# A change to a kernel

A Trainium2 kernel in raw Bass. Each change is traced through the code before it is run; then its result is given, and at the end why.

## The inputs

The reference program's inputs, by name, type and shape:

~~~text
x: float32 [6250, 256]
src: int32 [200000]
dst: int32 [200000]
edge_weight: float32 [200000]
L0_gnn_ln6_g: float32 [256]
L0_gnn_ln6_b: float32 [256]
L0_gnn_W6: float32 [256, 256]
L0_gnn_b6: float32 [256]
L0_gnn_ln7_g: float32 [256]
L0_gnn_ln7_b: float32 [256]
L0_gnn_W7: float32 [256, 256]
L0_gnn_b7: float32 [256]
L0_gnn_Wp: float32 [256, 256]
L0_gnn_bp: float32 [256]
L0_mix_Wq: float32 [256, 256]
L0_mix_Wk: float32 [256, 256]
L0_mix_Wv: float32 [256, 256]
L0_mix_Wm: float32 [256, 256]
L0_mix_W1: float32 [512, 512]
L0_mix_W2: float32 [512, 256]
L0_mix_g1: float32 [256]
L0_mix_b1: float32 [256]
L0_mix_g2: float32 [256]
L0_mix_b2: float32 [256]
L0_ffn_Wg: float32 [256, 8]
L0_ffn_bg: float32 [8]
L0_ffn_W1: float32 [8, 256, 512]
L0_ffn_b1: float32 [8, 512]
L0_ffn_W2: float32 [8, 512, 256]
L0_ffn_b2: float32 [8, 256]
~~~

## The kernel

This version passes the check below. Parts that the changes do not touch are left out, as marked.

~~~python
from contextlib import ExitStack
import numpy as np
import concourse.bass as bass
from concourse import mybir
ALU = mybir.AluOpType
ACT = mybir.ActivationFunctionType
AX = mybir.AxisListType
F32 = mybir.dt.float32
I32 = mybir.dt.int32
P = 128
N_NODES, N_EDGES, D = 6250, 200000, 256
KB = D // P
W = -(-N_NODES // P)
NCH = -(-N_EDGES // P)
U = 4
PIECES = 8
STATIC = U * PIECES
GSLOTS = 16
SSLOTS = 8
NCOL = -(-(NCH + STATIC + 2 * U) // 8) * 8
RB = -(-NCH // P)
REST_FROM = NCOL
HEADS, HD = 8, 32
HPB = P // HD
NE, HID = 8, 512
HBLK = HID // P
EPS = 1e-5
ATT_EPS = 1e-6
DEGU = 8
DEG_STEPS = -(-NCH // DEGU)
DEG_STEPS += DEG_STEPS % 2
RSQRT_BITS = 0x5F3759DF
NEWTON = 3
LN_LINKS = 5 + 3 * NEWTON
WEIGHT_LOADS = 20
N_CONSTS = 15
assert W % 2 == 1 and DEG_STEPS * DEGU <= NCOL
class Chain:
    def __init__(self, eng, sem, per, turn):
        self.eng, self.sem, self.per, self.turn, self.n = eng, sem, per, turn, 0
    def link(self, ins):
        self.n += 1
        ins.then_inc(self.sem, 1)
        self.eng.wait_ge(self.sem, self.turn * self.per + self.n)
def gps_kernel(nc, x, src_cols, dst_cols, ew_cols, dst_rows, vecs, W6T, W7T, WpT, Wq, Wk, Wv, Wm, W1, W2,
               ln_cols, mix_cols, Wg, bg, eW1, eb1, eW2, eb2, out):
    with ExitStack() as ctx:
        def sb(name, shape, dt=F32):
            return ctx.enter_context(nc.sbuf_tensor(name, shape, dt))
        sems = {}
        class Sems:
            def __getitem__(self, name):
                if name not in sems:
                    sems[name] = ctx.enter_context(nc.semaphore(name))
                return sems[name]
        s = Sems()
        dve_, act_, pe_, pool_, sp_ = nc.vector, nc.scalar, nc.tensor, nc.gpsimd, nc.sync
        xn_d = nc.dram_tensor("xn_d", [(W + 1) * P, D], F32).ap()
        h1_d = nc.dram_tensor("h1_d", [(W + 1) * P, D], F32).ap()
        h2_d = nc.dram_tensor("h2_d", [(W + 2) * P, D], F32).ap()
        x1_d = nc.dram_tensor("x1_d", [(W + 1) * P, D], F32).ap()
        r_d = nc.dram_tensor("r_d", [(W + 1) * P, D], F32).ap()
        def rows(table, block):
            return table[bass.ds(block * P, P), :]
        ident = sb("ident", [P, P])
        ones_row = sb("ones_row", [1, P])
        zero_tile = sb("zero_tile", [P, D])
        iota_p = sb("iota_p", [P, P])
        iota_w = sb("iota_w", [P, W])
        win_first = sb("win_first", [P, W])
        chunk_id = sb("chunk_id", [P, RB])
        headmask = sb("headmask", [P, HPB])
        lowtri = sb("lowtri", [P, NE, NE])
        valid = sb("valid", [P, W])
        src1 = sb("src1", [P, NCOL], I32)
        src2 = sb("src2", [P, NCOL], I32)
        dst_f = sb("dst_f", [P, NCOL])
        ew = sb("ew", [P, NCOL])
        w6 = sb("w6", [P, KB, D]); w7 = sb("w7", [P, KB, D]); wp = sb("wp", [P, KB, D])
# ... lines 80 to 86 left out
        wg = sb("wg", [P, KB, NE]); bgr = sb("bgr", [P, NE])
        ew1 = sb("ew1", [P, NE, KB, HID]); ew2 = sb("ew2", [P, NE, HBLK, D])
        eb1c = sb("eb1c", [P, NE, HBLK]); eb2r = sb("eb2r", [NE, D])
        tab = sb("tab", [1, 7, W], I32)
        dis = sb("dis", [P, W + 1])
        idx_s = sb("idx_s", [P, GSLOTS], I32); idx_r = sb("idx_r", [P, U], I32)
        gs = sb("gs", [P, GSLOTS, D]); gr = sb("gr", [P, U, D])
        ss = sb("ss", [P, SSLOTS, P]); sr = sb("sr", [P, U, P])
        iw = sb("iw", [P, P])
        hself = sb("hself", [P, D])
        kvx = sb("kvx", [P, KB, P + HPB])
# ... lines 98 to 104 left out
        hT = [sb(f"hT{i}", [P, HBLK, P]) for i in range(2)]
# ... lines 106 to 110 left out
        bank = [ctx.enter_context(nc.psum_tensor(f"bank{i}", [P, 512], F32)) for i in range(8)]
        def half(b, n=P):
            return bank[b][:, 0:KB * n].rearrange("p (k n) -> p k n", k=KB)
        acc = bank[0][:, 0:D]
        def wide(b):
            return bank[b][:, 0:D]
# ... lines 117 to 125 left out
        dst_i = flat_e2[:, 2 * NCOL:3 * NCOL].bitcast(I32)
# ... lines 127 to 137 left out
        rg = flat_e1[0:1, at + 4 * W:at + 10 * W].rearrange("p (a w) -> p a w", w=W)
        rg_i = flat_e1[0:1, at + 10 * W:at + 12 * W].bitcast(I32).rearrange("p (a w) -> p a w", w=W)
        cmin = flat_e1[:, at + 12 * W:at + 12 * W + RB]
        cmax = flat_e1[:, at + 12 * W + RB:at + 12 * W + 2 * RB]
        assert at + 12 * W + 2 * RB <= NE * KB * HID and 4 * NCOL <= NE * HBLK * D
        assert 2 * RB * P <= GSLOTS * D
        block = ctx.enter_context(nc.Block())
        def window_table(eng, layer, w):
            lo = eng.value_load(tab[0:1, 0, bass.ds(w, 1)], min_val=0, max_val=NCH)
            end = eng.value_load(tab[0:1, 1, bass.ds(w, 1)], min_val=STATIC + 1, max_val=NCOL - U + 1)
            off = eng.value_load(tab[0:1, 2 + layer, bass.ds(w, 1)], min_val=0, max_val=(2 * W + 1) * NCOL)
            return lo, end, off
        def rest_table(eng, layer, w):
            n = eng.value_load(tab[0:1, 4, bass.ds(w, 1)], min_val=U, max_val=NCOL)
            base = eng.value_load(tab[0:1, 5 + layer, bass.ds(w, 1)], min_val=0, max_val=2 * W * NCOL)
            return n, base
        def rest_first(eng, lo):
            return lo + STATIC
        @block.sync
        def _(sp):
            for dst_t, src_t in ((dst_i, dst_cols), (ew[:, :], ew_cols), (src1[:, :], src_cols)):
                sp.dma_start(dst_t, src_t).then_inc(s["edges_in"], 16)
            sp.dma_start(drow_i, dst_rows).then_inc(s["rows_in"], 16)
            for i in range(2):
# ... lines 162 to 176 left out
                n += 6
            assert n == WEIGHT_LOADS
            sp.wait_ge(s["consts"], N_CONSTS)
            for table, b in ((xn_d, W), (h1_d, W), (h2_d, W + 1), (x1_d, W), (r_d, 0)):
                sp.dma_start(rows(table, b), zero_tile[:, :]).then_inc(s["blank_out"], 16)
            def tile(t, b, p):
                r0 = sp.snap(t * P) if not isinstance(t, int) else t * P
                r1 = sp.snap((t + 2) * P) if not isinstance(t, int) else (t + 2) * P
                sp.wait_ge(s["xn_done"], t + 1)
                sp.dma_start(xn_d[bass.ds(r0, P), :], t_b[b][:, :]).then_inc(s[f"xn_out{b}"], 16)
                sp.dma_start(t_a[b][:, :], x[bass.ds(r1, P), :]).then_inc(s[f"x_in{b}"], 16)
                sp.wait_ge(s["h1_done"], t + 1)
                sp.dma_start(h1_d[bass.ds(r0, P), :], u4[:, :]).then_inc(s["h1_out"], 16)
            tile(0, 0, 0)
            with sp.Fori(0, (W - 1) // 2) as p:
                tile(2 * p + 1, 1, p)
                tile(2 * p + 2, 0, p + 1)
            sp.wait_ge(s["blank_out"], 16 * 5)
            sp.wait_ge(s["kv_acc"], W)
            sp.wait_ge(s["h1_out"], 16 * W)
            for b in range(2):
                sp.wait_ge(s[f"xn_out{b}"], 16 * ((W + 1 - b) // 2))
            sp.sem_inc(s["table1"], 1)
            sp.dma_start(hself[:, :], rows(h1_d, 0)).then_inc(s["self_in"], 16)
            sp.dma_start(u1[:, :], rows(xn_d, 0)).then_inc(s["xn_in"], 16)
            for e in range(NE):
                sp.dma_start(ew1[:, e, :, :], eW1[e].rearrange("(k p) n -> p k n", p=P)).then_inc(s["experts_in"], 16)
                sp.dma_start(ew2[:, e, :, :], eW2[e].rearrange("(k p) n -> p k n", p=P)).then_inc(s["experts_in"], 16)
            with sp.Fori(0, W) as w:
                here, after = sp.snap(w * P), sp.snap((w + 1) * P)
                sp.wait_ge(s["self_used"], w + 1)
                sp.dma_start(hself[:, :], h1_d[bass.ds(after, P), :]).then_inc(s["self_in"], 16)
                sp.wait_ge(s["r_done"], w)
                sp.dma_start(u2[:, :], x[bass.ds(here, P), :]).then_inc(s["x_again"], 16)
                sp.wait_ge(s["h2_done"], w + 1)
# ... lines 212 to 250 left out
        def _(pool):
            c = s["consts"]
            n = 0
            def const(ins):
                nonlocal n
                n += 1
                ins.then_inc(c, 1)
# ... lines 258 to 262 left out
            const(pool.memset(lowtri[:, :, :], 1.0))
            const(pool.iota(iota_p[:, :], [[1, P]], channel_multiplier=0, allow_small_or_imprecise_dtypes=True))
            const(pool.iota(iota_w[:, :], [[1, W]], channel_multiplier=0, allow_small_or_imprecise_dtypes=True))
            const(pool.iota(win_first[:, :], [[P, W]], channel_multiplier=0, allow_small_or_imprecise_dtypes=True))
            const(pool.iota(chunk_id[:, :], [[P, RB]], channel_multiplier=1, allow_small_or_imprecise_dtypes=True))
            pool.wait_ge(c, n)
            const(pool.affine_select(out=ident[:, :], in_=ident[:, :], compare_op=ALU.not_equal, fill=1.0, base=0,
# ... lines 270 to 287 left out
                pool.sem_inc(s["pool_gate"], 1)
                pool.tensor_tensor(oh_win[b], oh_win[b], wts, ALU.mult).then_inc(s["oh_win"], 1)
            with pool.Fori(0, DEG_STEPS // 2) as p:
                deg_step(2 * p, 0)
                deg_step(2 * p + 1, 1)
            def gathers(layer, table, src):
                pool.wait_ge(s[f"table{layer + 1}"], 1)
                pool.wait_ge(s["tab_set"], 7)
                with pool.Fori(0, W) as w:
                    lo, end, off = window_table(pool, layer, w)
                    v = layer * W * STATIC + w * STATIC
                    for n in range(STATIC):
                        slot = n % GSLOTS
                        if n % U == 0:
                            pool.wait_ge(s["main_used"], v + n + U)
                            pool.sem_inc(s["pool_gate"], 1)
                            pool.tensor_copy(idx_s[:, slot:slot + U], src[:, bass.ds(lo + n, U)]).then_inc(s["idx_set"], U)
                            pool.wait_ge(s["idx_set"], v + n + U)
                            pool.sem_inc(s["pool_gate"], 1)
                        pool.indirect_dma_start(
                            gs[:, slot, :], None, table[:, :],
                            bass.IndirectOffsetOnAxis(ap=idx_s[:, slot:slot + 1], axis=0)).then_inc(s[f"main_in{slot}"], 16)
                    with pool.Fori(rest_first(pool, lo), end, U) as col0:
                        pool.wait_ge(s["rest_used"], col0 + off + U)
                        pool.sem_inc(s["pool_gate"], 1)
                        pool.tensor_copy(idx_r[:, :], src[:, bass.ds(col0, U)]).then_inc(s["idx_rest_set"], U)
                        pool.wait_ge(s["idx_rest_set"], col0 + off + U)
                        pool.sem_inc(s["pool_gate"], 1)
                        for j in range(U):
                            pool.indirect_dma_start(
                                gr[:, j, :], None, table[:, :],
                                bass.IndirectOffsetOnAxis(ap=idx_r[:, j:j + 1], axis=0)).then_inc(s[f"rest_in{j}"], 16)
            gathers(0, h1_d, src1)
            gathers(1, h2_d, src2)
        @block.scalar
        def _(act):
            act.wait_ge(s["consts"], N_CONSTS)
# ... lines 325 to 419 left out
        def _(dve):
# ... lines 421 to 423 left out
            ch.link(dve.tensor_copy(drow_f, drow_i))
            dve.tensor_reduce(cmin, drow_f, AX.X, ALU.min)
            ch.link(dve.tensor_reduce(cmax, drow_f, AX.X, ALU.max))
            wins = win_first[:, :].unsqueeze(2).to_broadcast([P, W, RB])
            ch.link(dve.tensor_scalar(cmin, cmin, float(1 - P), None, ALU.add))
            dve.tensor_tensor(touch[0], wins, cmin.unsqueeze(1).to_broadcast([P, W, RB]), ALU.is_ge)
            ch.link(dve.tensor_tensor(touch[1], wins, cmax.unsqueeze(1).to_broadcast([P, W, RB]), ALU.is_le))
# ... lines 431 to 441 left out
            ch.link(dve.tensor_copy(dst_hi, tmp_i))
            ch.link(dve.tensor_scalar(tmp_i, dst_i, P - 1, None, ALU.bitwise_and))
            ch.link(dve.tensor_copy(dst_lo, tmp_i))
            dve.tensor_scalar(src2[:, :], src1[:, :], P, None, ALU.add).then_inc(s["dst_parts"], 2)
            dve.wait_ge(s["range_max"], 1)
            first, ngr, rest, cum = rg[:, 0, :], rg[:, 1, :], rg[:, 2, :], rg[:, 3, :]
            ch.link(dve.tensor_scalar(first, range_all[0:1, 0:W], -1.0, float(NCH), ALU.mult, ALU.add))
            ch.link(dve.tensor_tensor(ngr, range_all[0:1, W:2 * W], first, ALU.subtract))
            ch.link(dve.tensor_scalar(rg_i[:, 0, :], ngr, float(U - 1), 0.0, ALU.add, ALU.max))
            ch.link(dve.tensor_scalar(rg_i[:, 1, :], rg_i[:, 0, :], 2, None, ALU.arith_shift_right))
            ch.link(dve.tensor_scalar(rest, rg_i[:, 1, :], float(PIECES + 1), float(-PIECES), ALU.max, ALU.add))
            step, a, b = 1, 2, 3
            while step < W:
                dve.tensor_copy(rg[:, b, 0:step], rg[:, a, 0:step])
                ch.link(dve.tensor_tensor(rg[:, b, step:W], rg[:, a, step:W], rg[:, a, 0:W - step], ALU.add))
                a, b, step = b, (4 if b == 3 else 3), 2 * step
            total = rg[:, a, :]
            dve.tensor_scalar(tab[:, 4, :], rest, float(U), None, ALU.mult).then_inc(s["tab_set"], 1)
            ch.link(dve.tensor_scalar(rg[:, 1, :], rest, float(U), float(STATIC), ALU.mult, ALU.add))
            dve.tensor_copy(tab[:, 0, :], first).then_inc(s["tab_set"], 1)
            dve.tensor_tensor(tab[:, 1, :], first, rg[:, 1, :], ALU.add).then_inc(s["tab_set"], 1)
            ch.link(dve.tensor_tensor(rg[:, 5, :], total, rest, ALU.subtract))
            dve.tensor_scalar(tab[:, 5, :], rg[:, 5, :], float(U), None, ALU.mult).then_inc(s["tab_set"], 1)
            ch.link(dve.tensor_scalar(rg[:, 1, 0:1], total[:, W - 1:W], float(U), None, ALU.mult))
            dve.tensor_scalar(tab[:, 6, :], rg[:, 5, :], float(U), rg[:, 1, 0:1], ALU.mult, ALU.add).then_inc(s["tab_set"], 1)
            ch.link(dve.tensor_scalar(rg[:, 5, :], rg[:, 5, :], float(U), float(REST_FROM - STATIC), ALU.mult, ALU.add))
            ch.link(dve.tensor_tensor(rg[:, 5, :], rg[:, 5, :], first, ALU.subtract))
            dve.tensor_copy(tab[:, 2, :], rg[:, 5, :]).then_inc(s["tab_set"], 1)
            dve.tensor_scalar(tab[:, 3, :], rg[:, 5, :], rg[:, 1, 0:1], None, ALU.add).then_inc(s["tab_set"], 1)
            dve.wait_ge(s["weights_in"], 16 * WEIGHT_LOADS)
            dve.tensor_tensor(vec[:, 5, :], vec[:, 4, :], vec[:, 2, :], ALU.add)
            dve.wait_ge(s["shift_ps"], 3)
# ... lines 474 to 532 left out
            dve.wait_ge(s["x_in1"], 16 * ((W + 1) // 2))
            dve.wait_ge(s["z_tp"], W)
            dve.memset(u3[:, :], 0.0).then_inc(s["z1_done"], 1)
            def scatter_group(layer, v, k, first):
                dve.wait_ge(s["main_used"], v + k * U + U + GSLOTS - SSLOTS)
                for j in range(U):
                    c = first + (k * U + j)
                    m = dve.tensor_scalar(ss[:, (k * U + j) % SSLOTS, :], iw[:, :], dst_f[:, bass.ds(c, 1)],
                                          ew[:, bass.ds(c, 1)], ALU.is_equal, ALU.mult)
                m.then_inc(s["main_set"], U)
            def scatter_rest(lo, end, off):
                with dve.Fori(lo + STATIC, end, U) as col0:
                    dve.wait_ge(s["rest_used"], col0 + off + U)
                    for j in range(U):
                        m = dve.tensor_scalar(sr[:, j, :], iw[:, :], dst_f[:, bass.ds(col0 + j, 1)],
                                              ew[:, bass.ds(col0 + j, 1)], ALU.is_equal, ALU.mult)
                    m.then_inc(s["rest_set"], U)
            def window_nodes(layer, w):
                dve.tensor_scalar(iw[:, :], iota_p[:, :], win_first[:, bass.ds(w, 1)], None,
                                  ALU.add).then_inc(s["iw_set"], 1)
                dve.wait_ge(s["iw_set"], layer * W + w + 1)
            dve.wait_ge(s["tab_set"], 7)
            with dve.Fori(0, W) as w:
                tc = Chain(dve, s["dve_l1"], 3 * LN_LINKS + 6, w)
                lo, end, off = window_table(dve, 0, w)
                v = w * STATIC
                window_nodes(0, w)
                scatter_group(0, v, 0, lo)
                for k in range(PIECES):
                    if k + 1 < PIECES:
                        scatter_group(0, v, k + 1, lo)
                    if k == 1:
                        dve.wait_ge(s["q_ps"], w + 1)
                        dve.tensor_scalar(t_a[0][:, :], wide(2), 0.0, None, ALU.min).then_inc(s["q_min"], 1)
                    if k == 2:
                        dve.wait_ge(s["q_exp"], w + 1)
                        dve.wait_ge(s["nd_ps"], w)
                        dve.scalar_tensor_tensor(out=t_b[0][:, :], in0=wide(2), scalar=0.0, in1=t_a[1][:, :],
                                                 op0=ALU.max, op1=ALU.add).then_inc(s["q_done"], 1)
                    if k == 3:
                        dve.wait_ge(s["nd_ps"], w + 1)
                        nd = half(3, P + HPB)
                        tc.link(dve.tensor_scalar(zden[:, :, :], nd[:, :, P:P + HPB], ATT_EPS, None, ALU.add))
# ... lines 576 to 580 left out
                                nd[:, kb, 0:P].rearrange("p (h d) -> p h d", h=HPB),
                                zrec[:, kb, :].unsqueeze(2).to_broadcast([P, HPB, HD]), ALU.mult)
                        m.then_inc(s["msg_done"], 1)
                    if k == 5:
                        dve.wait_ge(s["m_ps"], w + 1)
                        layer_norm(dve, tc, wide(4), u7[:, :], st, mv, rstd).then_inc(s["mn_done"], 1)
                scatter_rest(lo, end, off)
                dve.wait_ge(s["rest_used"], end + off + U)
                dve.scalar_tensor_tensor(out=t_b[1][:, :], in0=acc, scalar=dis[:, bass.ds(w + 1, 1)], in1=vec[:, 0, :],
                                         op0=ALU.mult, op1=ALU.add).then_inc(s["acc_read"], 1)
                dve.wait_ge(s["acc_read"], w + 1)
# ... lines 592 to 622 left out
            def window2(w, msgs=True, epilogue=True):
                if msgs:
                    lo, end, off = window_table(dve, 1, w)
                    v = (W + w) * STATIC
                    window_nodes(1, w)
                    scatter_group(1, v, 0, lo)
                dve.wait_ge(s["out_stored"], 16 * w)
                dve.wait_ge(s["x3b_done"], w)
                dve.tensor_copy(mask_c[:, :], mask_n[:, :]).then_inc(s["mask_set"], 1)
                dve.tensor_copy(u8[:, :], u6[:, :]).then_inc(s["facc"], 1)
                dve.wait_ge(s["mask_set"], w + 1)
                tc = Chain(dve, s["dve_l2"], LN_LINKS + 5, w)
                for k in range(PIECES):
                    if msgs and k + 1 < PIECES:
                        scatter_group(1, v, k + 1, lo)
                    if epilogue and k == 1:
                        dve.wait_ge(s["p_ps"], w + 1)
                        dve.wait_ge(s["r_in"], 16 * (w + 1))
# ... lines 641 to 662 left out
                    assert tc.n == tc.per, tc.n
                if msgs:
                    scatter_rest(lo, end, off)
                    dve.wait_ge(s["rest_used"], end + off + U)
                    dve.scalar_tensor_tensor(out=u7[:, :], in0=acc, scalar=dis[:, bass.ds(w + 1, 1)], in1=vec[:, 1, :],
                                             op0=ALU.mult, op1=ALU.add).then_inc(s["acc2_read"], 1)
                    dve.wait_ge(s["acc2_read"], w + 1)
# ... lines 670 to 678 left out
        @block.tensor
        def _(pe):
            pe.sem_inc(s["deg_used"], 2)
            pe.sem_inc(s["main_used"], GSLOTS)
            pe.sem_inc(s["rest_used"], REST_FROM + U)
            pe.sem_inc(s["rest_set"], REST_FROM)
            pe.sem_inc(s["idx_rest_set"], REST_FROM)
            pe.wait_ge(s["consts"], N_CONSTS)
            pe.wait_ge(s["weights_in"], 16 * WEIGHT_LOADS)
            def mm(out_ap, lhsT, rhs, first, last, **kw):
                return pe.matmul(out_ap, lhsT, rhs, start=first, stop=last, **kw)
# ... lines 690 to 750 left out
            def messages(turn, v, k):
                pe.wait_ge(s["main_set"], v + k * U + U)
                for n in range(k * U, k * U + U):
                    pe.wait_ge(s[f"main_in{n % GSLOTS}"], 16 * (turn * (STATIC // GSLOTS) + n // GSLOTS + 1))
                    mm(acc, ss[:, n % SSLOTS, :], gs[:, n % GSLOTS, :], False, True,
                       skip_group_check=True).then_inc(s["main_used"], 1)
            def rest_messages(n, base):
                with pe.Fori(0, n, U) as i:
                    pe.wait_ge(s["rest_set"], base + i + (REST_FROM + U))
                    for j in range(U):
                        pe.wait_ge(s[f"rest_in{j}"], (base + i) * (16 // U) + 16)
                        mm(acc, sr[:, j, :], gr[:, j, :], False, True, skip_group_check=True).then_inc(s["rest_used"], 1)
            pe.wait_ge(s["kvx_set"], 1)
            pe.wait_ge(s["tab_set"], 7)
# ... lines 765 to 768 left out
            def next_h(w):
                pe.wait_ge(s["z1T_set"], w + 1)
                pe.wait_ge(s["h2_done"], w)
                by_rows(7, zT, w7, s["h7_ps"], bias=hb[:, 1, :])
            with pe.Fori(0, W) as w:
                n_rest, base = rest_table(pe, 0, w)
                v = w * STATIC
                pe.wait_ge(s["acc_read"], w)
                pe.wait_ge(s["self_in"], 16 * (w + 1))
                mm(acc, ident[:, :], hself[:, :], True, True).then_inc(s["self_used"], 1)
                for k in range(PIECES):
# ... lines 780 to 790 left out
                            for i in range(KB):
                                m = mm(half(2)[:, j, :], wq[:, i, j * P:(j + 1) * P], xT[:, i, :], i == 0, i == KB - 1)
                        m.then_inc(s["q_ps"], 1)
                    if k == 3:
                        pe.wait_ge(s["q_done"], w + 1)
                        pe.wait_ge(s["msg_done"], w)
                        for j in range(KB):
                            m = mm(half(3, P + HPB)[:, j, :], t_b[0][:, j * P:(j + 1) * P], kvx[:, j, :], True, True)
                        m.then_inc(s["nd_ps"], 1)
                    if k == 4:
                        pe.wait_ge(s["msg_done"], w + 1)
                        flip(5, u8, s["msg_tp"])
                    if k == 5:
                        pe.wait_ge(s["msgT_set"], w + 1)
                        pe.wait_ge(s["r_done"], w)
                        by_rows(4, mT, wm, s["m_ps"])
                    if k == 6:
                        pe.wait_ge(s["mn_done"], w + 1)
                        flip(5, u7, s["mn_tp"])
                    if k == 7:
                        pe.wait_ge(s["mnT_set"], w + 1)
                        pe.wait_ge(s["hr_done"], HBLK * w)
                        for j in range(HBLK):
                            for i in range(2 * KB):
                                m = mm(bank[6][:, j * P:(j + 1) * P], w1[:, i, j * P:(j + 1) * P],
                                       (xT if i < KB else nT)[:, i % KB, :], i == 0, i == 2 * KB - 1)
                        m.then_inc(s["hh_ps"], 1)
                rest_messages(n_rest, base)
                pe.wait_ge(s["hr_done"], HBLK * (w + 1))
                for i in range(HBLK):
                    m = mm(wide(4), hT[0][:, i, :], w2[:, i, :], i == 0, i == HBLK - 1)
                m.then_inc(s["y1_ps"], 1)
            next_h_turn(W)
            next_h(W)
            pe.sem_inc(s["y_ps"], 2)
# ... lines 826 to 840 left out
                m.then_inc(s["y_ps"], 1)
            def window2(w, msgs=True, epilogue=True):
                if msgs:
                    n_rest, base = rest_table(pe, 1, w)
                    v = (W + w) * STATIC
                    pe.wait_ge(s["acc2_read"], w)
                    pe.wait_ge(s["self2_in"], 16 * (w + 1))
# ... lines 848 to 875 left out
                    hidden(w, k)
                    if k:
                        expert_out(w, k - 1)
                if msgs:
                    rest_messages(n_rest, base)
                expert_out(w, NE - 1)
            with pe.Fori(0, W) as w:
# ... lines 883 to 885 left out
def kernel(**inputs):
# ... lines 887 to 889 left out
    src, dst, ew = a["src"].astype(np.int32), a["dst"].astype(np.int32), a["edge_weight"]
# ... lines 891 to 912 left out
    args = [nc.dram_tensor(f"in_{n}", v.shape, mybir.dt.from_np(v.dtype), kind="ExternalInput").ap()
            for n, v in arrays.items()]
    out = nc.dram_tensor("out", ((W + 2) * P, D), F32, kind="ExternalOutput").ap()
# ... lines 916 to 919 left out
~~~

## The check

Each version is built for the chip and then run in the instruction-level simulator with its race detector on. The run must end, and the outputs must be finite and agree with the reference within bounds. A version can fail by a data race, a semaphore race, a deadlock, NaN or inf, wrong values, a read of memory that it has not written, or a refusal by the build. The simulator fills memory that was never written with NaN and refuses most reads of bytes that still belong to an earlier tile. The race detector takes semaphore waits and drains, with what follows from them, as order. Queue order serves between TensorE's matmuls and transposes, except in the row-tile case below; on another engine it does not order a compute instruction's write after an earlier compute instruction's read, whatever the distance. It also counts as data races, when nothing orders them, two engines on one PSUM bank and 32-partition quadrant, reads included; two matmuls from different row tiles of one tiling mode into one bank and quadrant; and two Pool instructions in which different Q7 cores both read or both write the same 16 partitions, the cores being counted from each operand's start partition. A wait on an engine's compute instruction covers its earlier compute instructions. Most reads of SBUF or PSUM bytes last written under another tensor's name are refused, padding included.

## Change 1, to the kernel above

~~~diff
--- before.py
+++ after.py
@@ -15,8 +15,9 @@
 U = 4
 PIECES = 8
 STATIC = U * PIECES
-GSLOTS = 16
-SSLOTS = 8
+SLOTS = 16
+AHEAD = 3
+RU = 2
 NCOL = -(-(NCH + STATIC + 2 * U) // 8) * 8
 RB = -(-NCH // P)
 REST_FROM = NCOL
@@ -33,7 +34,7 @@
 NEWTON = 3
 LN_LINKS = 5 + 3 * NEWTON
 WEIGHT_LOADS = 20
-N_CONSTS = 15
+N_CONSTS = 16
 assert W % 2 == 1 and DEG_STEPS * DEGU <= NCOL
 class Chain:
     def __init__(self, eng, sem, per, turn):
@@ -56,7 +57,7 @@
         s = Sems()
         dve_, act_, pe_, pool_, sp_ = nc.vector, nc.scalar, nc.tensor, nc.gpsimd, nc.sync
         xn_d = nc.dram_tensor("xn_d", [(W + 1) * P, D], F32).ap()
-        h1_d = nc.dram_tensor("h1_d", [(W + 1) * P, D], F32).ap()
+        h1_d = nc.dram_tensor("h1_d", [(W + 2) * P, D], F32).ap()
         h2_d = nc.dram_tensor("h2_d", [(W + 2) * P, D], F32).ap()
         x1_d = nc.dram_tensor("x1_d", [(W + 1) * P, D], F32).ap()
         r_d = nc.dram_tensor("r_d", [(W + 1) * P, D], F32).ap()
@@ -67,13 +68,12 @@
         zero_tile = sb("zero_tile", [P, D])
         iota_p = sb("iota_p", [P, P])
         iota_w = sb("iota_w", [P, W])
-        win_first = sb("win_first", [P, W])
+        win_first = sb("win_first", [P, W + 1])
         chunk_id = sb("chunk_id", [P, RB])
         headmask = sb("headmask", [P, HPB])
         lowtri = sb("lowtri", [P, NE, NE])
         valid = sb("valid", [P, W])
-        src1 = sb("src1", [P, NCOL], I32)
-        src2 = sb("src2", [P, NCOL], I32)
+        src_row = sb("src_row", [P, NCOL], I32)
         dst_f = sb("dst_f", [P, NCOL])
         ew = sb("ew", [P, NCOL])
         w6 = sb("w6", [P, KB, D]); w7 = sb("w7", [P, KB, D]); wp = sb("wp", [P, KB, D])
@@ -87,11 +87,11 @@
         wg = sb("wg", [P, KB, NE]); bgr = sb("bgr", [P, NE])
         ew1 = sb("ew1", [P, NE, KB, HID]); ew2 = sb("ew2", [P, NE, HBLK, D])
         eb1c = sb("eb1c", [P, NE, HBLK]); eb2r = sb("eb2r", [NE, D])
-        tab = sb("tab", [1, 7, W], I32)
+        tab = sb("tab", [1, 7, W + 1], I32)
         dis = sb("dis", [P, W + 1])
-        idx_s = sb("idx_s", [P, GSLOTS], I32); idx_r = sb("idx_r", [P, U], I32)
-        gs = sb("gs", [P, GSLOTS, D]); gr = sb("gr", [P, U, D])
-        ss = sb("ss", [P, SSLOTS, P]); sr = sb("sr", [P, U, P])
+        idx_s = sb("idx_s", [P, SLOTS], I32); idx_r = sb("idx_r", [P, RU], I32)
+        gs = sb("gs", [P, SLOTS, D]); gr = sb("gr", [P, RU, D])
+        ss = sb("ss", [P, SLOTS, P]); sr = sb("sr", [P, RU, P])
         iw = sb("iw", [P, P])
         hself = sb("hself", [P, D])
         kvx = sb("kvx", [P, KB, P + HPB])
@@ -140,22 +140,22 @@
         cmin = flat_e1[:, at + 12 * W:at + 12 * W + RB]
         cmax = flat_e1[:, at + 12 * W + RB:at + 12 * W + 2 * RB]
         assert at + 12 * W + 2 * RB <= NE * KB * HID and 4 * NCOL <= NE * HBLK * D
-        assert 2 * RB * P <= GSLOTS * D
+        assert 2 * RB * P <= SLOTS * D
         block = ctx.enter_context(nc.Block())
+        def first_column(eng, w):
+            return eng.value_load(tab[0:1, 0, bass.ds(w, 1)], min_val=0, max_val=NCH)
         def window_table(eng, layer, w):
-            lo = eng.value_load(tab[0:1, 0, bass.ds(w, 1)], min_val=0, max_val=NCH)
-            end = eng.value_load(tab[0:1, 1, bass.ds(w, 1)], min_val=STATIC + 1, max_val=NCOL - U + 1)
+            lo = first_column(eng, w)
+            end = eng.value_load(tab[0:1, 1, bass.ds(w, 1)], min_val=STATIC + 1, max_val=NCOL - RU + 1)
             off = eng.value_load(tab[0:1, 2 + layer, bass.ds(w, 1)], min_val=0, max_val=(2 * W + 1) * NCOL)
             return lo, end, off
         def rest_table(eng, layer, w):
-            n = eng.value_load(tab[0:1, 4, bass.ds(w, 1)], min_val=U, max_val=NCOL)
+            n = eng.value_load(tab[0:1, 4, bass.ds(w, 1)], min_val=RU, max_val=NCOL)
             base = eng.value_load(tab[0:1, 5 + layer, bass.ds(w, 1)], min_val=0, max_val=2 * W * NCOL)
             return n, base
-        def rest_first(eng, lo):
-            return lo + STATIC
         @block.sync
         def _(sp):
-            for dst_t, src_t in ((dst_i, dst_cols), (ew[:, :], ew_cols), (src1[:, :], src_cols)):
+            for dst_t, src_t in ((dst_i, dst_cols), (ew[:, :], ew_cols), (src_row[:, :], src_cols)):
                 sp.dma_start(dst_t, src_t).then_inc(s["edges_in"], 16)
             sp.dma_start(drow_i, dst_rows).then_inc(s["rows_in"], 16)
             for i in range(2):
@@ -177,35 +177,36 @@
                 n += 6
             assert n == WEIGHT_LOADS
             sp.wait_ge(s["consts"], N_CONSTS)
-            for table, b in ((xn_d, W), (h1_d, W), (h2_d, W + 1), (x1_d, W), (r_d, 0)):
+            for table, b in ((xn_d, W), (h1_d, 0), (h1_d, W + 1), (h2_d, W + 1), (x1_d, W), (r_d, 0)):
                 sp.dma_start(rows(table, b), zero_tile[:, :]).then_inc(s["blank_out"], 16)
             def tile(t, b, p):
                 r0 = sp.snap(t * P) if not isinstance(t, int) else t * P
+                r_h = sp.snap((t + 1) * P) if not isinstance(t, int) else (t + 1) * P
                 r1 = sp.snap((t + 2) * P) if not isinstance(t, int) else (t + 2) * P
                 sp.wait_ge(s["xn_done"], t + 1)
                 sp.dma_start(xn_d[bass.ds(r0, P), :], t_b[b][:, :]).then_inc(s[f"xn_out{b}"], 16)
                 sp.dma_start(t_a[b][:, :], x[bass.ds(r1, P), :]).then_inc(s[f"x_in{b}"], 16)
                 sp.wait_ge(s["h1_done"], t + 1)
-                sp.dma_start(h1_d[bass.ds(r0, P), :], u4[:, :]).then_inc(s["h1_out"], 16)
+                sp.dma_start(h1_d[bass.ds(r_h, P), :], u4[:, :]).then_inc(s["h1_out"], 16)
             tile(0, 0, 0)
             with sp.Fori(0, (W - 1) // 2) as p:
                 tile(2 * p + 1, 1, p)
                 tile(2 * p + 2, 0, p + 1)
-            sp.wait_ge(s["blank_out"], 16 * 5)
+            sp.wait_ge(s["blank_out"], 16 * 6)
             sp.wait_ge(s["kv_acc"], W)
             sp.wait_ge(s["h1_out"], 16 * W)
             for b in range(2):
                 sp.wait_ge(s[f"xn_out{b}"], 16 * ((W + 1 - b) // 2))
             sp.sem_inc(s["table1"], 1)
-            sp.dma_start(hself[:, :], rows(h1_d, 0)).then_inc(s["self_in"], 16)
+            sp.dma_start(hself[:, :], rows(h1_d, 1)).then_inc(s["self_in"], 16)
             sp.dma_start(u1[:, :], rows(xn_d, 0)).then_inc(s["xn_in"], 16)
             for e in range(NE):
                 sp.dma_start(ew1[:, e, :, :], eW1[e].rearrange("(k p) n -> p k n", p=P)).then_inc(s["experts_in"], 16)
                 sp.dma_start(ew2[:, e, :, :], eW2[e].rearrange("(k p) n -> p k n", p=P)).then_inc(s["experts_in"], 16)
             with sp.Fori(0, W) as w:
-                here, after = sp.snap(w * P), sp.snap((w + 1) * P)
+                here, after, after2 = sp.snap(w * P), sp.snap((w + 1) * P), sp.snap((w + 2) * P)
                 sp.wait_ge(s["self_used"], w + 1)
-                sp.dma_start(hself[:, :], h1_d[bass.ds(after, P), :]).then_inc(s["self_in"], 16)
+                sp.dma_start(hself[:, :], h1_d[bass.ds(after2, P), :]).then_inc(s["self_in"], 16)
                 sp.wait_ge(s["r_done"], w)
                 sp.dma_start(u2[:, :], x[bass.ds(here, P), :]).then_inc(s["x_again"], 16)
                 sp.wait_ge(s["h2_done"], w + 1)
@@ -263,7 +264,8 @@
             const(pool.memset(lowtri[:, :, :], 1.0))
             const(pool.iota(iota_p[:, :], [[1, P]], channel_multiplier=0, allow_small_or_imprecise_dtypes=True))
             const(pool.iota(iota_w[:, :], [[1, W]], channel_multiplier=0, allow_small_or_imprecise_dtypes=True))
-            const(pool.iota(win_first[:, :], [[P, W]], channel_multiplier=0, allow_small_or_imprecise_dtypes=True))
+            const(pool.memset(win_first[:, W:W + 1], 0.0))
+            const(pool.iota(win_first[:, 0:W], [[P, W]], channel_multiplier=0, allow_small_or_imprecise_dtypes=True))
             const(pool.iota(chunk_id[:, :], [[P, RB]], channel_multiplier=1, allow_small_or_imprecise_dtypes=True))
             pool.wait_ge(c, n)
             const(pool.affine_select(out=ident[:, :], in_=ident[:, :], compare_op=ALU.not_equal, fill=1.0, base=0,
@@ -290,35 +292,30 @@
             with pool.Fori(0, DEG_STEPS // 2) as p:
                 deg_step(2 * p, 0)
                 deg_step(2 * p + 1, 1)
-            def gathers(layer, table, src):
+            def gathers(layer, table):
                 pool.wait_ge(s[f"table{layer + 1}"], 1)
-                pool.wait_ge(s["tab_set"], 7)
                 with pool.Fori(0, W) as w:
-                    lo, end, off = window_table(pool, layer, w)
                     v = layer * W * STATIC + w * STATIC
                     for n in range(STATIC):
-                        slot = n % GSLOTS
+                        slot = n % SLOTS
                         if n % U == 0:
-                            pool.wait_ge(s["main_used"], v + n + U)
-                            pool.sem_inc(s["pool_gate"], 1)
-                            pool.tensor_copy(idx_s[:, slot:slot + U], src[:, bass.ds(lo + n, U)]).then_inc(s["idx_set"], U)
                             pool.wait_ge(s["idx_set"], v + n + U)
                             pool.sem_inc(s["pool_gate"], 1)
                         pool.indirect_dma_start(
                             gs[:, slot, :], None, table[:, :],
                             bass.IndirectOffsetOnAxis(ap=idx_s[:, slot:slot + 1], axis=0)).then_inc(s[f"main_in{slot}"], 16)
-                    with pool.Fori(rest_first(pool, lo), end, U) as col0:
-                        pool.wait_ge(s["rest_used"], col0 + off + U)
+                        if n == STATIC // 2:
+                            n_rest, base = rest_table(pool, layer, w)
+                    with pool.Fori(0, n_rest, RU) as i:
+                        pool.wait_ge(s["idx_rest_set"], base + i + RU)
                         pool.sem_inc(s["pool_gate"], 1)
-                        pool.tensor_copy(idx_r[:, :], src[:, bass.ds(col0, U)]).then_inc(s["idx_rest_set"], U)
-                        pool.wait_ge(s["idx_rest_set"], col0 + off + U)
-                        pool.sem_inc(s["pool_gate"], 1)
-                        for j in range(U):
+                        for j in range(RU):
                             pool.indirect_dma_start(
                                 gr[:, j, :], None, table[:, :],
                                 bass.IndirectOffsetOnAxis(ap=idx_r[:, j:j + 1], axis=0)).then_inc(s[f"rest_in{j}"], 16)
-            gathers(0, h1_d, src1)
-            gathers(1, h2_d, src2)
+            pool.wait_ge(s["tab_set"], 7)
+            gathers(0, h1_d)
+            gathers(1, h2_d)
         @block.scalar
         def _(act):
             act.wait_ge(s["consts"], N_CONSTS)
@@ -424,7 +421,7 @@
             ch.link(dve.tensor_copy(drow_f, drow_i))
             dve.tensor_reduce(cmin, drow_f, AX.X, ALU.min)
             ch.link(dve.tensor_reduce(cmax, drow_f, AX.X, ALU.max))
-            wins = win_first[:, :].unsqueeze(2).to_broadcast([P, W, RB])
+            wins = win_first[:, 0:W].unsqueeze(2).to_broadcast([P, W, RB])
             ch.link(dve.tensor_scalar(cmin, cmin, float(1 - P), None, ALU.add))
             dve.tensor_tensor(touch[0], wins, cmin.unsqueeze(1).to_broadcast([P, W, RB]), ALU.is_ge)
             ch.link(dve.tensor_tensor(touch[1], wins, cmax.unsqueeze(1).to_broadcast([P, W, RB]), ALU.is_le))
@@ -442,32 +439,33 @@
             ch.link(dve.tensor_copy(dst_hi, tmp_i))
             ch.link(dve.tensor_scalar(tmp_i, dst_i, P - 1, None, ALU.bitwise_and))
             ch.link(dve.tensor_copy(dst_lo, tmp_i))
-            dve.tensor_scalar(src2[:, :], src1[:, :], P, None, ALU.add).then_inc(s["dst_parts"], 2)
+            dve.tensor_scalar(src_row[:, :], src_row[:, :], P, None, ALU.add).then_inc(s["dst_parts"], 2)
             dve.wait_ge(s["range_max"], 1)
             first, ngr, rest, cum = rg[:, 0, :], rg[:, 1, :], rg[:, 2, :], rg[:, 3, :]
             ch.link(dve.tensor_scalar(first, range_all[0:1, 0:W], -1.0, float(NCH), ALU.mult, ALU.add))
             ch.link(dve.tensor_tensor(ngr, range_all[0:1, W:2 * W], first, ALU.subtract))
-            ch.link(dve.tensor_scalar(rg_i[:, 0, :], ngr, float(U - 1), 0.0, ALU.add, ALU.max))
-            ch.link(dve.tensor_scalar(rg_i[:, 1, :], rg_i[:, 0, :], 2, None, ALU.arith_shift_right))
-            ch.link(dve.tensor_scalar(rest, rg_i[:, 1, :], float(PIECES + 1), float(-PIECES), ALU.max, ALU.add))
+            ch.link(dve.tensor_scalar(rg_i[:, 0, :], ngr, float(RU - 1), 0.0, ALU.add, ALU.max))
+            ch.link(dve.tensor_scalar(rg_i[:, 1, :], rg_i[:, 0, :], RU.bit_length() - 1, None, ALU.arith_shift_right))
+            ch.link(dve.tensor_scalar(rest, rg_i[:, 1, :], float(STATIC // RU + 1), float(-STATIC // RU), ALU.max, ALU.add))
             step, a, b = 1, 2, 3
             while step < W:
                 dve.tensor_copy(rg[:, b, 0:step], rg[:, a, 0:step])
                 ch.link(dve.tensor_tensor(rg[:, b, step:W], rg[:, a, step:W], rg[:, a, 0:W - step], ALU.add))
                 a, b, step = b, (4 if b == 3 else 3), 2 * step
             total = rg[:, a, :]
-            dve.tensor_scalar(tab[:, 4, :], rest, float(U), None, ALU.mult).then_inc(s["tab_set"], 1)
-            ch.link(dve.tensor_scalar(rg[:, 1, :], rest, float(U), float(STATIC), ALU.mult, ALU.add))
-            dve.tensor_copy(tab[:, 0, :], first).then_inc(s["tab_set"], 1)
-            dve.tensor_tensor(tab[:, 1, :], first, rg[:, 1, :], ALU.add).then_inc(s["tab_set"], 1)
+            dve.tensor_scalar(tab[:, 4, 0:W], rest, float(RU), None, ALU.mult).then_inc(s["tab_set"], 1)
+            ch.link(dve.tensor_scalar(rg[:, 1, :], rest, float(RU), float(STATIC), ALU.mult, ALU.add))
+            dve.tensor_copy(tab[:, 0, W:W + 1], first[:, 0:1])
+            dve.tensor_copy(tab[:, 0, 0:W], first).then_inc(s["tab_set"], 1)
+            dve.tensor_tensor(tab[:, 1, 0:W], first, rg[:, 1, :], ALU.add).then_inc(s["tab_set"], 1)
             ch.link(dve.tensor_tensor(rg[:, 5, :], total, rest, ALU.subtract))
-            dve.tensor_scalar(tab[:, 5, :], rg[:, 5, :], float(U), None, ALU.mult).then_inc(s["tab_set"], 1)
-            ch.link(dve.tensor_scalar(rg[:, 1, 0:1], total[:, W - 1:W], float(U), None, ALU.mult))
-            dve.tensor_scalar(tab[:, 6, :], rg[:, 5, :], float(U), rg[:, 1, 0:1], ALU.mult, ALU.add).then_inc(s["tab_set"], 1)
-            ch.link(dve.tensor_scalar(rg[:, 5, :], rg[:, 5, :], float(U), float(REST_FROM - STATIC), ALU.mult, ALU.add))
+            dve.tensor_scalar(tab[:, 5, 0:W], rg[:, 5, :], float(RU), None, ALU.mult).then_inc(s["tab_set"], 1)
+            ch.link(dve.tensor_scalar(rg[:, 1, 0:1], total[:, W - 1:W], float(RU), None, ALU.mult))
+            dve.tensor_scalar(tab[:, 6, 0:W], rg[:, 5, :], float(RU), rg[:, 1, 0:1], ALU.mult, ALU.add).then_inc(s["tab_set"], 1)
+            ch.link(dve.tensor_scalar(rg[:, 5, :], rg[:, 5, :], float(RU), float(REST_FROM - STATIC), ALU.mult, ALU.add))
             ch.link(dve.tensor_tensor(rg[:, 5, :], rg[:, 5, :], first, ALU.subtract))
-            dve.tensor_copy(tab[:, 2, :], rg[:, 5, :]).then_inc(s["tab_set"], 1)
-            dve.tensor_scalar(tab[:, 3, :], rg[:, 5, :], rg[:, 1, 0:1], None, ALU.add).then_inc(s["tab_set"], 1)
+            dve.tensor_copy(tab[:, 2, 0:W], rg[:, 5, :]).then_inc(s["tab_set"], 1)
+            dve.tensor_scalar(tab[:, 3, 0:W], rg[:, 5, :], rg[:, 1, 0:1], None, ALU.add).then_inc(s["tab_set"], 1)
             dve.wait_ge(s["weights_in"], 16 * WEIGHT_LOADS)
             dve.tensor_tensor(vec[:, 5, :], vec[:, 4, :], vec[:, 2, :], ALU.add)
             dve.wait_ge(s["shift_ps"], 3)
@@ -533,43 +531,47 @@
             dve.wait_ge(s["x_in1"], 16 * ((W + 1) // 2))
             dve.wait_ge(s["z_tp"], W)
             dve.memset(u3[:, :], 0.0).then_inc(s["z1_done"], 1)
-            def scatter_group(layer, v, k, first):
-                dve.wait_ge(s["main_used"], v + k * U + U + GSLOTS - SSLOTS)
+            def scatter_group(v, k, first):
+                dve.wait_ge(s["main_used"], v + k * U + U)
+                slot = k * U % SLOTS
+                dve.tensor_copy(idx_s[:, slot:slot + U], src_row[:, bass.ds(first + k * U, U)]).then_inc(s["idx_set"], U)
                 for j in range(U):
                     c = first + (k * U + j)
-                    m = dve.tensor_scalar(ss[:, (k * U + j) % SSLOTS, :], iw[:, :], dst_f[:, bass.ds(c, 1)],
+                    m = dve.tensor_scalar(ss[:, slot + j, :], iw[:, :], dst_f[:, bass.ds(c, 1)],
                                           ew[:, bass.ds(c, 1)], ALU.is_equal, ALU.mult)
                 m.then_inc(s["main_set"], U)
             def scatter_rest(lo, end, off):
-                with dve.Fori(lo + STATIC, end, U) as col0:
-                    dve.wait_ge(s["rest_used"], col0 + off + U)
-                    for j in range(U):
+                with dve.Fori(lo + STATIC, end, RU) as col0:
+                    dve.wait_ge(s["rest_used"], col0 + off + RU)
+                    dve.tensor_copy(idx_r[:, :], src_row[:, bass.ds(col0, RU)]).then_inc(s["idx_rest_set"], RU)
+                    for j in range(RU):
                         m = dve.tensor_scalar(sr[:, j, :], iw[:, :], dst_f[:, bass.ds(col0 + j, 1)],
                                               ew[:, bass.ds(col0 + j, 1)], ALU.is_equal, ALU.mult)
-                    m.then_inc(s["rest_set"], U)
-            def window_nodes(layer, w):
-                dve.tensor_scalar(iw[:, :], iota_p[:, :], win_first[:, bass.ds(w, 1)], None,
+                    m.then_inc(s["rest_set"], RU)
+            def begin_window(layer, w, node_w):
+                dve.tensor_scalar(iw[:, :], iota_p[:, :], win_first[:, bass.ds(node_w, 1)], None,
                                   ALU.add).then_inc(s["iw_set"], 1)
                 dve.wait_ge(s["iw_set"], layer * W + w + 1)
+                first = first_column(dve, node_w)
+                for k in range(AHEAD):
+                    scatter_group((layer * W + w) * STATIC, k, first)
             dve.wait_ge(s["tab_set"], 7)
+            begin_window(0, 0, 0)
             with dve.Fori(0, W) as w:
                 tc = Chain(dve, s["dve_l1"], 3 * LN_LINKS + 6, w)
                 lo, end, off = window_table(dve, 0, w)
                 v = w * STATIC
-                window_nodes(0, w)
-                scatter_group(0, v, 0, lo)
                 for k in range(PIECES):
-                    if k + 1 < PIECES:
-                        scatter_group(0, v, k + 1, lo)
+                    if k + AHEAD < PIECES:
+                        scatter_group(v, k + AHEAD, lo)
                     if k == 1:
                         dve.wait_ge(s["q_ps"], w + 1)
                         dve.tensor_scalar(t_a[0][:, :], wide(2), 0.0, None, ALU.min).then_inc(s["q_min"], 1)
-                    if k == 2:
                         dve.wait_ge(s["q_exp"], w + 1)
                         dve.wait_ge(s["nd_ps"], w)
                         dve.scalar_tensor_tensor(out=t_b[0][:, :], in0=wide(2), scalar=0.0, in1=t_a[1][:, :],
                                                  op0=ALU.max, op1=ALU.add).then_inc(s["q_done"], 1)
-                    if k == 3:
+                    if k == 2:
                         dve.wait_ge(s["nd_ps"], w + 1)
                         nd = half(3, P + HPB)
                         tc.link(dve.tensor_scalar(zden[:, :, :], nd[:, :, P:P + HPB], ATT_EPS, None, ALU.add))
@@ -581,11 +583,13 @@
                                 nd[:, kb, 0:P].rearrange("p (h d) -> p h d", h=HPB),
                                 zrec[:, kb, :].unsqueeze(2).to_broadcast([P, HPB, HD]), ALU.mult)
                         m.then_inc(s["msg_done"], 1)
-                    if k == 5:
+                    if k == 4:
                         dve.wait_ge(s["m_ps"], w + 1)
                         layer_norm(dve, tc, wide(4), u7[:, :], st, mv, rstd).then_inc(s["mn_done"], 1)
                 scatter_rest(lo, end, off)
-                dve.wait_ge(s["rest_used"], end + off + U)
+                dve.wait_ge(s["rest_set"], end + off)
+                begin_window(0, w + 1, w + 1)
+                dve.wait_ge(s["rest_used"], end + off + RU)
                 dve.scalar_tensor_tensor(out=t_b[1][:, :], in0=acc, scalar=dis[:, bass.ds(w + 1, 1)], in1=vec[:, 0, :],
                                          op0=ALU.mult, op1=ALU.add).then_inc(s["acc_read"], 1)
                 dve.wait_ge(s["acc_read"], w + 1)
@@ -624,8 +628,6 @@
                 if msgs:
                     lo, end, off = window_table(dve, 1, w)
                     v = (W + w) * STATIC
-                    window_nodes(1, w)
-                    scatter_group(1, v, 0, lo)
                 dve.wait_ge(s["out_stored"], 16 * w)
                 dve.wait_ge(s["x3b_done"], w)
                 dve.tensor_copy(mask_c[:, :], mask_n[:, :]).then_inc(s["mask_set"], 1)
@@ -633,8 +635,8 @@
                 dve.wait_ge(s["mask_set"], w + 1)
                 tc = Chain(dve, s["dve_l2"], LN_LINKS + 5, w)
                 for k in range(PIECES):
-                    if msgs and k + 1 < PIECES:
-                        scatter_group(1, v, k + 1, lo)
+                    if msgs and k + AHEAD < PIECES:
+                        scatter_group(v, k + AHEAD, lo)
                     if epilogue and k == 1:
                         dve.wait_ge(s["p_ps"], w + 1)
                         dve.wait_ge(s["r_in"], 16 * (w + 1))
@@ -663,7 +665,9 @@
                     assert tc.n == tc.per, tc.n
                 if msgs:
                     scatter_rest(lo, end, off)
-                    dve.wait_ge(s["rest_used"], end + off + U)
+                    dve.wait_ge(s["rest_set"], end + off)
+                    begin_window(1, w + 1, w + 1)
+                    dve.wait_ge(s["rest_used"], end + off + RU)
                     dve.scalar_tensor_tensor(out=u7[:, :], in0=acc, scalar=dis[:, bass.ds(w + 1, 1)], in1=vec[:, 1, :],
                                              op0=ALU.mult, op1=ALU.add).then_inc(s["acc2_read"], 1)
                     dve.wait_ge(s["acc2_read"], w + 1)
@@ -679,10 +683,9 @@
         @block.tensor
         def _(pe):
             pe.sem_inc(s["deg_used"], 2)
-            pe.sem_inc(s["main_used"], GSLOTS)
-            pe.sem_inc(s["rest_used"], REST_FROM + U)
+            pe.sem_inc(s["main_used"], SLOTS)
+            pe.sem_inc(s["rest_used"], REST_FROM + RU)
             pe.sem_inc(s["rest_set"], REST_FROM)
-            pe.sem_inc(s["idx_rest_set"], REST_FROM)
             pe.wait_ge(s["consts"], N_CONSTS)
             pe.wait_ge(s["weights_in"], 16 * WEIGHT_LOADS)
             def mm(out_ap, lhsT, rhs, first, last, **kw):
@@ -751,14 +754,14 @@
             def messages(turn, v, k):
                 pe.wait_ge(s["main_set"], v + k * U + U)
                 for n in range(k * U, k * U + U):
-                    pe.wait_ge(s[f"main_in{n % GSLOTS}"], 16 * (turn * (STATIC // GSLOTS) + n // GSLOTS + 1))
-                    mm(acc, ss[:, n % SSLOTS, :], gs[:, n % GSLOTS, :], False, True,
+                    pe.wait_ge(s[f"main_in{n % SLOTS}"], 16 * (turn * (STATIC // SLOTS) + n // SLOTS + 1))
+                    mm(acc, ss[:, n % SLOTS, :], gs[:, n % SLOTS, :], False, True,
                        skip_group_check=True).then_inc(s["main_used"], 1)
             def rest_messages(n, base):
-                with pe.Fori(0, n, U) as i:
-                    pe.wait_ge(s["rest_set"], base + i + (REST_FROM + U))
-                    for j in range(U):
-                        pe.wait_ge(s[f"rest_in{j}"], (base + i) * (16 // U) + 16)
+                with pe.Fori(0, n, RU) as i:
+                    pe.wait_ge(s["rest_set"], base + i + (REST_FROM + RU))
+                    for j in range(RU):
+                        pe.wait_ge(s[f"rest_in{j}"], (base + i) * (16 // RU) + 16)
                         mm(acc, sr[:, j, :], gr[:, j, :], False, True, skip_group_check=True).then_inc(s["rest_used"], 1)
             pe.wait_ge(s["kvx_set"], 1)
             pe.wait_ge(s["tab_set"], 7)
@@ -771,7 +774,6 @@
                 pe.wait_ge(s["h2_done"], w)
                 by_rows(7, zT, w7, s["h7_ps"], bias=hb[:, 1, :])
             with pe.Fori(0, W) as w:
-                n_rest, base = rest_table(pe, 0, w)
                 v = w * STATIC
                 pe.wait_ge(s["acc_read"], w)
                 pe.wait_ge(s["self_in"], 16 * (w + 1))
@@ -791,23 +793,23 @@
                             for i in range(KB):
                                 m = mm(half(2)[:, j, :], wq[:, i, j * P:(j + 1) * P], xT[:, i, :], i == 0, i == KB - 1)
                         m.then_inc(s["q_ps"], 1)
-                    if k == 3:
+                    if k == 2:
                         pe.wait_ge(s["q_done"], w + 1)
                         pe.wait_ge(s["msg_done"], w)
                         for j in range(KB):
                             m = mm(half(3, P + HPB)[:, j, :], t_b[0][:, j * P:(j + 1) * P], kvx[:, j, :], True, True)
                         m.then_inc(s["nd_ps"], 1)
-                    if k == 4:
+                    if k == 3:
                         pe.wait_ge(s["msg_done"], w + 1)
                         flip(5, u8, s["msg_tp"])
-                    if k == 5:
+                    if k == 4:
                         pe.wait_ge(s["msgT_set"], w + 1)
                         pe.wait_ge(s["r_done"], w)
                         by_rows(4, mT, wm, s["m_ps"])
-                    if k == 6:
+                    if k == 5:
                         pe.wait_ge(s["mn_done"], w + 1)
                         flip(5, u7, s["mn_tp"])
-                    if k == 7:
+                    if k == 6:
                         pe.wait_ge(s["mnT_set"], w + 1)
                         pe.wait_ge(s["hr_done"], HBLK * w)
                         for j in range(HBLK):
@@ -815,11 +817,13 @@
                                 m = mm(bank[6][:, j * P:(j + 1) * P], w1[:, i, j * P:(j + 1) * P],
                                        (xT if i < KB else nT)[:, i % KB, :], i == 0, i == 2 * KB - 1)
                         m.then_inc(s["hh_ps"], 1)
+                        n_rest, base = rest_table(pe, 0, w)
+                    if k == 7:
+                        pe.wait_ge(s["hr_done"], HBLK * (w + 1))
+                        for i in range(HBLK):
+                            m = mm(wide(4), hT[0][:, i, :], w2[:, i, :], i == 0, i == HBLK - 1)
+                        m.then_inc(s["y1_ps"], 1)
                 rest_messages(n_rest, base)
-                pe.wait_ge(s["hr_done"], HBLK * (w + 1))
-                for i in range(HBLK):
-                    m = mm(wide(4), hT[0][:, i, :], w2[:, i, :], i == 0, i == HBLK - 1)
-                m.then_inc(s["y1_ps"], 1)
             next_h_turn(W)
             next_h(W)
             pe.sem_inc(s["y_ps"], 2)
@@ -841,7 +845,6 @@
                 m.then_inc(s["y_ps"], 1)
             def window2(w, msgs=True, epilogue=True):
                 if msgs:
-                    n_rest, base = rest_table(pe, 1, w)
                     v = (W + w) * STATIC
                     pe.wait_ge(s["acc2_read"], w)
                     pe.wait_ge(s["self2_in"], 16 * (w + 1))
@@ -876,6 +879,8 @@
                     hidden(w, k)
                     if k:
                         expert_out(w, k - 1)
+                    if msgs and k == 6:
+                        n_rest, base = rest_table(pe, 1, w)
                 if msgs:
                     rest_messages(n_rest, base)
                 expert_out(w, NE - 1)
~~~

### Trace

1. The diff, in order.
- Constants: `GSLOTS`/`SSLOTS` become `SLOTS=16`, with `AHEAD=3`, `RU=2` and `N_CONSTS=16`.
- `h1_d` gains a block. `win_first` and `tab` gain a column. `src1`/`src2` merge into `src_row`. `ss` goes from 8 to 16 slots; `gr`, `sr` and `idx_r` go from 4 to 2.
- `first_column` is added; the bounds in the tables change.
- Sync: two blank blocks in `h1_d`, `blank_out` at 6, h1 rows shifted by one block, `hself` reads shifted.
- Pool: a memset of column W; `gathers` loses its index copies and its `main_used`/`rest_used` waits.
- DVE table setup: groups of `RU`, writes to `0:W`, one extra column of `tab` row 0.
- DVE loops: index copies arrive, `begin_window` replaces `window_nodes`, and attention steps move one k earlier.
- PE: semaphore seeds, slot arithmetic, attention steps one k earlier, the y1 matmuls at k 7, `rest_table` moved.

2. Constants. NCH = 1563, W = 49, NCOL = 1608. With `RU=2`, the shift is `RU.bit_length() - 1` = 1, so groups = (ngr+1)>>1. Then `rest` = max(groups, 17) - 16, at least 1, so `n_rest` is at least 2. `end` = first + 32 + 2*rest; with first = 1563 it is 1597, under the bound 1607. The static columns reach at most 1595. `off` = base + 1576 - first, at least 13, inside its minimum of 0.

3. Is every new cell written before it is read? `tab[:, 0, W:W + 1]` is copied without an increment, but the next DVE copy raises `tab_set`, and every reader waits for 7. A wait on an engine's compute instruction covers its earlier compute instructions. The increments are still seven (rows 4, 0, 1, 5, 6, 2, 3). Column W of the other rows is unwritten, and `window_table` and `rest_table` in the printed loops go only to w = 48. `win_first[:, W:W+1]` is set by Pool memset inside `const`, and the iota writes `0:W`: disjoint columns, same start partition. One const more gives 16.

4. `src_row` is added to in place. `dve.tensor_scalar(src_row[:, :], src_row[:, :], P, ...)` reads and writes the same elements, and the values stay below 2^24, so the fp32 ALU is exact. The old line read `src1` at the same place, after the same DMA. Do later DVE copies see it without a wait? The Trainium skill's VectorE page says queue order alone does not make a read after a write safe. Here `ch.link` on `first` and many later links wait on later DVE instructions, which covers this one.

5. h1 rows. `tile` writes blocks 1 to 49 through `r_h`; blocks 0 and 50 are blanked. Indices are now src + 128, matching the shift. `hself` starts at block 1; in trip w it fetches block w+2, and at w = 48 that is block 50, blanked and inside W+2 = 51 blocks. All six blank DMAs are counted before `table1`. Layer 1 already used src + 128 on `h2_d`.

6. Main slots: can DVE overwrite `idx_s` or `ss` under a reader? `main_used` is seeded with 16. Group k waits `v + k * U + U`, so matmuls done is at least v + 4k - 12, exactly the four matmuls that last used these slots (16 entries earlier). Those matmuls waited on `main_in{slot}`, so their gathers had read `idx_s`. Example: v = 32, k = 2 needs 44, hence 28 matmuls done; slots 8 to 11 were last used by n = 24 to 27. The wait covers it.

7. Pool no longer waits for `main_used`. What keeps a gather from overwriting `gs` under a matmul? It waits `idx_set >= v + n + U`; that increment is from a DVE copy issued after the `main_used` wait of step 6. The order is PE to DVE to Pool, held by semaphores. `idx_set` is incremented only by DVE, four per group, so the values agree with n.

8. Rest slots. col0 + off = 1608 + base + i. DVE waits `rest_used` for that plus 2; the seed is 1610, so base + i matmuls are done, all earlier ones. Pool waits `idx_rest_set` for base + i + 2, and the seed of `REST_FROM` has been removed to match. PE waits `rest_in{j}` for (base+i)*8 + 16: trip 0 gives 16, i = 2 gives 32. Each slot gets 16 per trip, so it is exact. Across layers `base` adds the total times 2 by row 6.

9. `iw` is rewritten early in `begin_window`. Are older scatters still reading it? `dve.wait_ge(s["rest_set"], end + off)` needs 1608 + base + n, reached only by the last rest scatter (at least one trip), and it covers all earlier DVE readers. After the write, `iw_set` is awaited: the initial call gives 1, trip w of layer 0 gives w+2, and the last gives 50. Layer 1 trip w waits 49 + w + 2, which follows 50 without a gap.

10. The turn between layers. At layer 0, w = 48, `begin_window(0, 49, 49)` uses column W: nodes from 0, `first[0]`, and entries from 49*32, which is layer 1's first v. That is the right window. At the end of layer 1 three surplus groups are written. k = 2 needs 98*32 - 4 matmuls, all of which PE performs, and no gather follows them.

11. Deadlock: does lookahead ask more of PE? The old loop at k did group k+1 and needed v + 4k matmuls done. The new one does k+3 and needs v + 4(k+3) + 4 - 16 = v + 4k. The demand is identical, with more groups already set. In `begin_window` group 2 needs 28 of the current 32, while all 32 are prepared and PE does not need `acc_read` again until its next window. No cycle there.

12. The attention chain, with q first on PE by the printed order. DVE k 1: `q_min`, wait `q_exp`, `q_done`. PE k 2: `q_done`, `nd_ps`. DVE k 2: `msg_done`, PE k 3. DVE k 4 waits `m_ps` from PE k 4. Here DVE has set group 7 first, needing groups 0 to 3, which PE issues by its k 3. PE k 5 and k 6 need `mn_done` and the ACT copies. `t_b[0]` is still guarded by `nd_ps` w, and `u8` and `u7` by the `nd_ps` and `m_ps` that follow the old flips on PE.

13. y1 now precedes the rest matmuls and waits `hr_done` HBLK*(w+1), fed by `hh_ps` at k 6. Bank 4 was read by the layer norm, and `mn_done` was awaited at k 5; the next write of bank 4 still waits `r_done`. Could ACT be held by `acc_read` before it produces hr? The ACT body is left out; no printed line shows such a wait. The messages use bank 0, so a `first_mm` in bank 4 leaves their bits alone.

14. Omitted readers of `win_first`, `gr` or `sr` views cannot be settled. SBUF: 6432 bytes are freed by `src2` and about 3 KiB by `gr`/`sr`, against 4 KiB added to `ss`, so the total shrinks. The int32 copies on VectorE between SBUF tiles are legal.

15. Weighing. No fault follows from a printed line. The riskiest new access is the DVE write of `idx_s` and `ss` for the next window before the accumulator is read; it closes with `dve.wait_ge(s["main_used"], v + k * U + U)`, and `iw` closes with the `rest_set` wait. The remaining doubt is the unseen ACT order against y1 at k 7. The forecast is a pass.

Verdict before the run: it passes the check (chance of passing: 82 in 100).

### Result

The version passed the check.

## Why change 1 passed

A near version failed with a data race:

~~~text
RaceCondition: Single-core race (core 0)
WRITE(iw) without proper synchronization with prior op READ(iw) which is DVE instruction #2205, but this WRITE is only synchronized with DVE instructions through #2201.
Prior Instruction I-2052 : DVE TensorScalarPtr out=[dt.float32@sr_set+128:[[256, 128], [1, 128]]] in=[dt.float32@iw_set:[[128, 128], [1, 128]], dt.float32@dst_f_set:R[DVE_tmp_2057][[1608, 128], [1, 1]], dt.float32@ew_set:R[DVE_tmp_2059][[1608, 128], [1, 1]]] op0=AluOpType.is_equal reverse0=False op1=AluOpType.mult reverse1=False apply_transpose=False is_tensor_scalar_addr=False is_scalar_tensor_tensor=False is_tensor_tensor_scan=False negate_second_output=False  update:S[rest_set]+=2
[cut]
~~~

From that version to this one:

~~~diff
--- before.py
+++ after.py
@@ -588,4 +588,5 @@
                         layer_norm(dve, tc, wide(4), u7[:, :], st, mv, rstd).then_inc(s["mn_done"], 1)
                 scatter_rest(lo, end, off)
+                dve.wait_ge(s["rest_set"], end + off)
                 begin_window(0, w + 1, w + 1)
                 dve.wait_ge(s["rest_used"], end + off + RU)
@@ -665,4 +666,5 @@
                 if msgs:
                     scatter_rest(lo, end, off)
+                    dve.wait_ge(s["rest_set"], end + off)
                     begin_window(1, w + 1, w + 1)
                     dve.wait_ge(s["rest_used"], end + off + RU)
~~~

The easiest place to break is `iw`. `begin_window` now rewrites it straight after `scatter_rest`, ahead of the accumulator read. In the old kernel `window_nodes` came in a later trip, after `dve.wait_ge(s["rest_used"], end + off + U)` and the `acc_read` wait. PE raises `rest_used` only after its own `rest_set` wait, so that wait covered the scatters.

In this version `dve.wait_ge(s["rest_set"], end + off)` does that work. `end + off` is 1608 + base + n, with `rest_set` seeded at 1608 and raised by 2 per trip. Only the last rest scatter reaches the value, and the wait also covers the earlier DVE readers.

The near version lacks exactly that line, in both layers. Its message names a WRITE of `iw` against a READ by DVE instruction #2205, ordered only through #2201. I-2052 writes `sr_set+128`, the second `sr` slot, and carries `rest_set+=2`, so it is the closing scatter of a rest trip. The message is cut and does not name the writer or the layer; the writer is likely the `iw` `tensor_scalar` in `begin_window`.

The deciding rule is the checker's: queue order on DVE does not order a write after an earlier read. Whether a chip would be harmed without the line is not run.

The trace in hindsight. The forecast was right. Step 9 decided it: it asked whether older scatters still read `iw` and closed on the `rest_set` wait that the near version lacks. Steps 6 to 8 close the slot reuse.



Recounted: group 2 at v = 32 waits for 44, so 28 matmuls; `iw_set` runs 50 then 51 across the layers; the lookahead demand is v + 4k matmuls both before and after.

Steps 12 and 13 rested partly on left-out lines: the PE placement of q, and the ACT body. The pass settles the ACT doubt about y1 at k 7 for the simulator, as well as the left-out readers in step 14.

To carry over. When a refill of a shared operand such as `iw` is moved ahead of the wait that used to follow its readers, check that another semaphore wait, at a value reached only once the last reader is done, or, where the readers are on that same engine, an explicit drain, stands before the new write on that same engine.
